# A change to a kernel

A Trainium2 kernel in raw Bass. Each change is traced through the code before it is run; then its result is given, and at the end why.

## The reference

~~~python
import numpy as np
import jax
import jax.numpy as jnp
def _softmax(x, axis=-1):
    return jax.nn.softmax(x, axis=axis)
def _gelu(x):
    return jax.nn.gelu(x, approximate=True)
def _silu(x):
    return jax.nn.silu(x)
def _sigmoid(x):
    return jax.nn.sigmoid(x)
def _layernorm(x, axis=-1, eps=1e-05):
    m = jnp.mean(x, axis=axis, keepdims=True)
    v = jnp.var(x, axis=axis, keepdims=True)
    return (x - m) / jnp.sqrt(v + eps)
def _scatter_add(tgt, idx, src, axis=0):
    return tgt.at[idx].add(src)
def _segment_sum(src, seg, n):
    return jax.ops.segment_sum(src, seg, n)
kernel_name = 'mk_xattn_seq_d1_seqx_r2_58c9fb'
def setup_inputs(seed: int=0):
    np.random.seed(seed)
    _w = jnp.asarray
    def _rec_inputs():
        import jax
        import jax.numpy as jnp
        _rk = jax.random.key(seed)
        x = -0.0003929 + 0.9999 * jax.random.normal(jax.random.fold_in(_rk, 1), (64, 512, 512), jnp.float32)
        _lenS = 512 - jax.random.randint(jax.random.fold_in(_rk, 7), (64,), 0, max(1, 512 // 4) + 1, jnp.int32)
        _lenS2 = 77 - jax.random.randint(jax.random.fold_in(_rk, 8), (64,), 0, max(1, 77 // 4) + 1, jnp.int32)
        _ctx_1024P = jax.random.normal(jax.random.fold_in(_rk, 11), (64, 16, 512), jnp.float32)
        _ctx_1024c = jax.random.dirichlet(jax.random.fold_in(_rk, 511), 0.3 * jnp.ones((16,), jnp.float32), (64, 77))
        _ctx_1024t = jnp.einsum('bsk,bkd->bsd', _ctx_1024c, _ctx_1024P)
        _ctx_1024t = _ctx_1024t * jax.lax.rsqrt(jnp.mean(jnp.square(_ctx_1024t)) + 1e-12) * 0.953939
        ctx_1024 = 2.81802e-05 + 1.00001 * (_ctx_1024t + 0.3 * jax.random.normal(jax.random.fold_in(_rk, 611), (64, 77, 512), jnp.float32))
        return (x, ctx_1024)
    x, ctx_1024 = _rec_inputs()
    def _L0_xattn_setup():
        import jax, jax.numpy as jnp
        import numpy as np
        B, SR, SF, D = (8, 1024, 1024, 512)
        key = jax.random.key(seed)
        k1, k2 = jax.random.split(key)
        H_real = jax.random.normal(k1, (B, SR, D), dtype=jnp.float32)
        H_fake = jax.random.normal(k2, (B, SF, D), dtype=jnp.float32)
        return {'H_real': H_real, 'H_fake': H_fake}
    _L0_xattn_all = _L0_xattn_setup()
    _L0_xattn_in = {k: v for k, v in _L0_xattn_all.items() if k in ()}
    del _L0_xattn_all
    return {'x': x, 'ctx_1024': ctx_1024}
def reference(x, ctx_1024):
    import jax
    import jax.numpy as jnp
    def _L0_xattn_ref(H_real, H_fake):
        import jax, jax.numpy as jnp
        import numpy as np
        B, SR, SF, D = (8, 1024, 1024, 512)
        scores = jnp.einsum('brd,bfd->brf', H_real, H_fake)
        weights = jax.nn.softmax(scores, axis=-1)
        context = jnp.einsum('brf,bfd->brd', weights, H_fake)
        return H_real + context
    x = _L0_xattn_ref(x, ctx_1024)
    return x
_drawn_inputs = setup_inputs
def setup_inputs(seed=0):
    import zlib
    import numpy as np
    out = dict(_drawn_inputs(seed))
    spreads = {}
    factors = {}
    for name, (base, spread) in spreads.items():
        noise = np.random.default_rng([zlib.crc32(name.encode()), seed]).standard_normal(out[name].shape)
        drawn = base * np.exp(spread * noise) if base else spread * noise
        out[name] = jnp.asarray(drawn.astype(out[name].dtype))
    for name, factor in factors.items():
        out[name] = (out[name] * factor).astype(out[name].dtype)
    return out
~~~

## The kernel

This version passes the check below.

~~~python
from contextlib import ExitStack
import concourse.bass as bass
from concourse import mybir
F32 = mybir.dt.float32
F32R = mybir.dt.float32r
ALU = mybir.AluOpType
ACT = mybir.ActivationFunctionType
AX = mybir.AxisListType
P = 128
UNROLL = 10
AHEAD = UNROLL - 3
DMA = 16
class Batch:
    def __init__(self, i, offset):
        assert offset >= 0
        self.index = i * UNROLL + offset
        self.slot = offset % UNROLL
        self.parity = offset % 2
        self.round = i + offset // UNROLL
        self.offset = offset
def cross_attention(nc, xT, ctxT, outT):
    B, _, C, R = xT.shape
    K = ctxT.shape[3]
    T = R // P
    assert UNROLL % 2 == 0 and 2 < AHEAD and C * R * 4 <= 4 * 2048
    PEEL = 2 + (B - 2) % UNROLL
    ROUNDS = (B - PEEL) // UNROLL
    with ExitStack() as stack:
        def sbuf(name, shape, dtype=F32):
            return stack.enter_context(nc.sbuf_tensor(name, shape, dtype))
        def psum(name, shape):
            return stack.enter_context(nc.psum_tensor(name, shape, F32))
        def semaphore(name):
            return stack.enter_context(nc.semaphore(name))
        x_sb = [sbuf(f"x_sb{s}", [P, C, R]) for s in range(UNROLL)]
        ctxT_sb = [sbuf(f"ctxT_sb{s}", [P, C, K]) for s in range(UNROLL)]
        identity = sbuf("identity", [P, P])
        neg_max = [sbuf(f"neg_max{s}", [P, T]) for s in range(2)]
        exps = [sbuf(f"exps{s}", [P, T, K]) for s in range(2)]
        row_sum = [sbuf(f"row_sum{s}", [P, T]) for s in range(2)]
        inv_sum = [sbuf(f"inv_sum{s}", [P, T]) for s in range(2)]
        probs = [sbuf(f"probs{s}", [P, T, K]) for s in range(2)]
        pT_high = [sbuf(f"pT_high{s}", [K, R], F32R) for s in range(2)]
        pT_low = [sbuf(f"pT_low{s}", [K, R], F32R) for s in range(2)]
        ctx_high = [sbuf(f"ctx_high{s}", [K, C * P], F32R) for s in range(2)]
        ctx_low = [sbuf(f"ctx_low{s}", [K, C * P], F32R) for s in range(2)]
        scores = [psum(f"scores{s}", [P, 512]) for s in range(2)]
        pT_ps = psum("pT_ps", [P, 512])
        ctx_ps = psum("ctx_ps", [P, 512])
        context = [psum(f"context{c}", [P, R]) for c in range(C)]
        x_loaded = [semaphore(f"x_loaded{s}") for s in range(UNROLL)]
        ctx_loaded = [semaphore(f"ctx_loaded{s}") for s in range(UNROLL)]
        stored = [semaphore(f"stored{s}") for s in range(UNROLL)]
        identity_zeroed = semaphore("identity_zeroed")
        identity_ready = semaphore("identity_ready")
        scores_ready = semaphore("scores_ready")
        neg_max_ready = semaphore("neg_max_ready")
        exps_ready = semaphore("exps_ready")
        inv_sum_ready = semaphore("inv_sum_ready")
        probs_ready = semaphore("probs_ready")
        pT_ready = semaphore("pT_ready")
        ctx_turned = semaphore("ctx_turned")
        pT_high_ready = semaphore("pT_high_ready")
        pT_low_ready = semaphore("pT_low_ready")
        ctx_high_ready = semaphore("ctx_high_ready")
        ctx_low_ready = semaphore("ctx_low_ready")
        context_ready = semaphore("context_ready")
        chunk_added = semaphore("chunk_added")
        def tiles(bank):
            return bank[:, 0:T * K].rearrange("p (t k) -> p t k", t=T)
        def steps(engine, step):
            for t in range(PEEL):
                step(0, t)
            with engine.Fori(0, ROUNDS) as i:
                for u in range(UNROLL):
                    step(i, PEEL + u)
            for t in range(B, B + 2):
                step(0, t)
        block = stack.enter_context(nc.Block())
        @block.sync
        def _(sp):
            def load(b):
                sp.dma_start(ctxT_sb[b.slot][:], ctxT[b.index]).then_inc(ctx_loaded[b.slot], DMA)
                sp.dma_start(x_sb[b.slot][:], xT[b.index]).then_inc(x_loaded[b.slot], DMA)
            def step(i, t):
                if t >= 2:
                    b = Batch(i, t - 2)
                    sp.wait_ge(chunk_added, b.index * C + C)
                    sp.dma_start(outT[b.index], x_sb[b.slot][:]).then_inc(stored[b.slot], DMA)
                if UNROLL <= t + AHEAD < B:
                    b = Batch(i, t + AHEAD)
                    sp.wait_ge(stored[b.slot], b.round * DMA)
                    load(b)
            for t in range(UNROLL):
                load(Batch(0, t))
            for t in range(PEEL):
                step(0, t)
            with sp.Fori(0, ROUNDS - 1) as i:
                for u in range(UNROLL):
                    step(i, PEEL + u)
            for t in range(B - UNROLL, B + 2):
                step(0, t)
            for s in range(UNROLL):
                sp.wait_ge(stored[s], len(range(s, B, UNROLL)) * DMA)
        @block.gpsimd
        def _(pool):
            nc.gpsimd.memset(identity[:], 0.0).then_inc(identity_zeroed, 1)
            pool.wait_ge(identity_zeroed, 1)
            nc.gpsimd.affine_select(out=identity[:], in_=identity[:], compare_op=ALU.not_equal, fill=1.0,
                                    base=0, pattern=[[-1, P]], channel_multiplier=1).then_inc(identity_ready, 1)
            def step(i, t):
                if t < B:
                    b = Batch(i, t)
                    pool.wait_ge(inv_sum_ready, b.index + 1)
                    if t >= 2:
                        pool.wait_ge(pT_ready, b.index - 1)
                    nc.gpsimd.tensor_tensor(probs[b.parity][:], exps[b.parity][:],
                                            inv_sum[b.parity][:].unsqueeze(2).to_broadcast([P, T, K]),
                                            ALU.mult).then_inc(probs_ready, 1)
            steps(pool, step)
        @block.tensor
        def _(pe):
            pe.wait_ge(identity_ready, 1)
            def score(b):
                pe.wait_ge(ctx_loaded[b.slot], b.round * DMA + DMA)
                pe.wait_ge(x_loaded[b.slot], b.round * DMA + DMA)
                if b.offset >= 2:
                    pe.wait_ge(exps_ready, b.index - 1)
                for t in range(T):
                    for c in range(C):
                        last = nc.tensor.matmul(tiles(scores[b.parity])[:, t, :],
                                                x_sb[b.slot][:, c, t * P:(t + 1) * P],
                                                ctxT_sb[b.slot][:, c, :], start=(c == 0), stop=(c == C - 1))
                last.then_inc(scores_ready, 1)
            def turn(b):
                if b.offset >= 1:
                    pe.wait_ge(ctx_low_ready, b.index)
                for c in range(C):
                    last = nc.tensor.transpose(ctx_ps[0:K, c * P:(c + 1) * P], ctxT_sb[b.slot][:, c, :],
                                               identity[:])
                last.then_inc(ctx_turned, 1)
                pe.wait_ge(probs_ready, b.index + 1)
                if b.offset >= 1:
                    pe.wait_ge(pT_low_ready, b.index)
                for t in range(T):
                    last = nc.tensor.transpose(pT_ps[0:K, t * P:(t + 1) * P], probs[b.parity][:, t, :],
                                               identity[:])
                last.then_inc(pT_ready, 1)
            def attend(b):
                pe.wait_ge(pT_low_ready, b.index + 1)
                pe.wait_ge(ctx_low_ready, b.index + 1)
                s = b.parity
                for c in range(C):
                    if b.offset >= 1:
                        pe.wait_ge(chunk_added, b.index * C - C + c + 1)
                    chunk = slice(c * P, (c + 1) * P)
                    nc.tensor.matmul(context[c][:], ctx_high[s][:, chunk], pT_high[s][:], start=True, stop=False)
                    nc.tensor.matmul(context[c][:], ctx_high[s][:, chunk], pT_low[s][:], start=False, stop=False)
                    nc.tensor.matmul(context[c][:], ctx_low[s][:, chunk], pT_high[s][:], start=False,
                                     stop=True).then_inc(context_ready, 1)
            def step(i, t):
                if t < B:
                    score(Batch(i, t))
                if 1 <= t < B + 1:
                    turn(Batch(i, t - 1))
                if t >= 2:
                    attend(Batch(i, t - 2))
            steps(pe, step)
        @block.scalar
        def _(act):
            def step(i, t):
                if 1 <= t < B + 1:
                    b = Batch(i, t - 1)
                    s = b.parity
                    act.wait_ge(ctx_turned, b.index + 1)
                    if t >= 3:
                        act.wait_ge(context_ready, b.index * C - C)
                    nc.scalar.activation(ctx_high[s][:], ctx_ps[0:K, :], ACT.Copy).then_inc(ctx_high_ready, 1)
                    act.wait_ge(pT_ready, b.index + 1)
                    nc.scalar.activation(pT_high[s][:], pT_ps[0:K, :], ACT.Copy).then_inc(pT_high_ready, 1)
                if t < B:
                    b = Batch(i, t)
                    s = b.parity
                    act.wait_ge(neg_max_ready, b.index + 1)
                    if t >= 2:
                        act.wait_ge(probs_ready, b.index - 1)
                    for r in range(T):
                        last = nc.scalar.activation(exps[s][:, r, :], tiles(scores[s])[:, r, :], ACT.Exp,
                                                    bias=neg_max[s][:, r:r + 1],
                                                    accum_out=row_sum[s][:, r:r + 1])
                    last.then_inc(exps_ready, 1)
            steps(act, step)
        @block.vector
        def _(dve):
            def add(b, c):
                dve.wait_ge(context_ready, b.index * C + c + 1)
                x = x_sb[b.slot][:, c, :]
                nc.vector.tensor_tensor(x, context[c][:], x, ALU.add).then_inc(chunk_added, 1)
            def low(b, bank, high, low_part, high_ready, done):
                dve.wait_ge(high_ready, b.index + 1)
                nc.vector.tensor_tensor(low_part[b.parity][:], bank[0:K, :], high[b.parity][:].bitcast(F32),
                                        ALU.subtract).then_inc(done, 1)
            def step(i, t):
                if t < B:
                    b = Batch(i, t)
                    dve.wait_ge(scores_ready, b.index + 1)
                    if t >= 2:
                        dve.wait_ge(exps_ready, b.index - 1)
                    nc.vector.tensor_reduce(neg_max[b.parity][:], tiles(scores[b.parity]), AX.X, ALU.max,
                                            negate=True).then_inc(neg_max_ready, 1)
                if 1 <= t < B + 1:
                    b = Batch(i, t - 1)
                    if t >= 3:
                        dve.wait_ge(context_ready, b.index * C - C)
                    low(b, ctx_ps, ctx_high, ctx_low, ctx_high_ready, ctx_low_ready)
                    low(b, pT_ps, pT_high, pT_low, pT_high_ready, pT_low_ready)
                if t >= 2:
                    for c in range(C):
                        add(Batch(i, t - 2), c)
                if t < B:
                    b = Batch(i, t)
                    dve.wait_ge(exps_ready, b.index + 1)
                    if t >= 2:
                        dve.wait_ge(probs_ready, b.index - 1)
                    nc.vector.reciprocal(inv_sum[b.parity][:], row_sum[b.parity][:]).then_inc(inv_sum_ready, 1)
            steps(dve, step)
def kernel(x, ctx_1024):
    import numpy as np
    import concourse.bacc as bacc
    from concourse.bass_utils import run_bass_kernel_spmd
    B, R, D = x.shape
    K = ctx_1024.shape[1]
    C = D // P
    xT = np.ascontiguousarray(np.asarray(x).reshape(B, R, C, P).transpose(0, 3, 2, 1))
    ctxT = np.ascontiguousarray(np.asarray(ctx_1024).reshape(B, K, C, P).transpose(0, 3, 2, 1))
    nc = bacc.Bacc("TRN2", target_bir_lowering=False, num_devices=1)
    xT_dram = nc.dram_tensor("xT", xT.shape, F32, kind="ExternalInput").ap()
    ctxT_dram = nc.dram_tensor("ctxT", ctxT.shape, F32, kind="ExternalInput").ap()
    outT_dram = nc.dram_tensor("outT", xT.shape, F32, kind="ExternalOutput").ap()
    cross_attention(nc, xT_dram, ctxT_dram, outT_dram)
    result = run_bass_kernel_spmd(nc, [{"xT": xT, "ctxT": ctxT}], core_ids=[0])
    outT = result.results[0]["outT"]
    return np.ascontiguousarray(outT.transpose(0, 3, 2, 1)).reshape(B, R, D)
~~~

## The check

Each version is built for the chip and then run in the instruction-level simulator with its race detector on. The run must end, and the outputs must be finite and agree with the reference within bounds. A version can fail by a data race, a semaphore race, a deadlock, NaN or inf, wrong values, a read of memory that it has not written, or a refusal by the build. The simulator fills memory that was never written with NaN and refuses most reads of bytes that still belong to an earlier tile.

## Change 1, to the kernel above

~~~diff
--- before.py
+++ after.py
@@ -8,6 +8,7 @@
 AX = mybir.AxisListType
 P = 128
 UNROLL = 10
+Q = 32
 AHEAD = UNROLL - 3
 DMA = 16
 class Batch:
@@ -22,6 +23,8 @@
     B, _, C, R = xT.shape
     K = ctxT.shape[3]
     T = R // P
+    Z = K - 2 * Q
+    assert 0 < Z and 2 * Z <= Q and R == C * P
     assert UNROLL % 2 == 0 and 2 < AHEAD and C * R * 4 <= 4 * 2048
     PEEL = 2 + (B - 2) % UNROLL
     ROUNDS = (B - PEEL) // UNROLL
@@ -39,11 +42,10 @@
         exps = [sbuf(f"exps{s}", [P, T, K]) for s in range(2)]
         row_sum = [sbuf(f"row_sum{s}", [P, T]) for s in range(2)]
         inv_sum = [sbuf(f"inv_sum{s}", [P, T]) for s in range(2)]
-        probs = [sbuf(f"probs{s}", [P, T, K]) for s in range(2)]
-        pT_high = [sbuf(f"pT_high{s}", [K, R], F32R) for s in range(2)]
-        pT_low = [sbuf(f"pT_low{s}", [K, R], F32R) for s in range(2)]
-        ctx_high = [sbuf(f"ctx_high{s}", [K, C * P], F32R) for s in range(2)]
-        ctx_low = [sbuf(f"ctx_low{s}", [K, C * P], F32R) for s in range(2)]
+        probs = [sbuf(f"probs{s}", [P, T, P]) for s in range(2)]
+        ctx_cols = [sbuf(f"ctx_cols{s}", [P, C, P]) for s in range(2)]
+        pT = [[sbuf(f"pT{s}_{n}", [P, R], F32R) for n in range(2)] for s in range(2)]
+        ctx = [[sbuf(f"ctx{s}_{n}", [P, C * P], F32R) for n in range(2)] for s in range(2)]
         scores = [psum(f"scores{s}", [P, 512]) for s in range(2)]
         pT_ps = psum("pT_ps", [P, 512])
         ctx_ps = psum("ctx_ps", [P, 512])
@@ -53,17 +55,21 @@
         stored = [semaphore(f"stored{s}") for s in range(UNROLL)]
         identity_zeroed = semaphore("identity_zeroed")
         identity_ready = semaphore("identity_ready")
+        pads_zeroed = semaphore("pads_zeroed")
         scores_ready = semaphore("scores_ready")
         neg_max_ready = semaphore("neg_max_ready")
         exps_ready = semaphore("exps_ready")
         inv_sum_ready = semaphore("inv_sum_ready")
         probs_ready = semaphore("probs_ready")
-        pT_ready = semaphore("pT_ready")
+        ctx_cols_ready = semaphore("ctx_cols_ready")
+        probs_turned = semaphore("probs_turned")
         ctx_turned = semaphore("ctx_turned")
-        pT_high_ready = semaphore("pT_high_ready")
-        pT_low_ready = semaphore("pT_low_ready")
         ctx_high_ready = semaphore("ctx_high_ready")
         ctx_low_ready = semaphore("ctx_low_ready")
+        probs_high_ready = semaphore("probs_high_ready")
+        probs_low0_ready = semaphore("probs_low0_ready")
+        probs_low_ready = semaphore("probs_low_ready")
+        probs_stacked = semaphore("probs_stacked")
         context_ready = semaphore("context_ready")
         chunk_added = semaphore("chunk_added")
         def tiles(bank):
@@ -108,19 +114,40 @@
             pool.wait_ge(identity_zeroed, 1)
             nc.gpsimd.affine_select(out=identity[:], in_=identity[:], compare_op=ALU.not_equal, fill=1.0,
                                     base=0, pattern=[[-1, P]], channel_multiplier=1).then_inc(identity_ready, 1)
-            def step(i, t):
-                if t < B:
-                    b = Batch(i, t)
+            def arrange_ctx(b):
+                cols, source = ctx_cols[b.parity], ctxT_sb[b.slot]
+                nc.gpsimd.tensor_copy(cols[:, :, 0:K], source[:])
+                nc.gpsimd.tensor_copy(cols[:, :, K:K + Z], source[:, :, 2 * Q:K])
+                nc.gpsimd.tensor_copy(cols[:, :, 3 * Q:P], source[:, :, 0:Q]).then_inc(ctx_cols_ready, 1)
+            def normalise(b):
+                scale = inv_sum[b.parity][:].unsqueeze(2)
+                for cols, keys in ((slice(0, K), slice(0, K)), (slice(K, K + Z), slice(2 * Q, K)),
+                                   (slice(3 * Q, P), slice(0, Q))):
+                    source = exps[b.parity][:, :, keys]
+                    last = nc.gpsimd.tensor_tensor(probs[b.parity][:, :, cols], source,
+                                                   scale.to_broadcast(list(source.shape)), ALU.mult)
+                last.then_inc(probs_ready, 1)
+            def step(i, t):
+                if t + 1 < B:
+                    b = Batch(i, t + 1)
+                    pool.wait_ge(ctx_loaded[b.slot], b.round * DMA + DMA)
+                    if t >= 1:
+                        pool.wait_ge(ctx_turned, b.index - 1)
+                if t < B:
+                    b = Batch(i, t)
+                    if t >= 2:
+                        pool.wait_ge(probs_turned, b.index - 1)
                     pool.wait_ge(inv_sum_ready, b.index + 1)
-                    if t >= 2:
-                        pool.wait_ge(pT_ready, b.index - 1)
-                    nc.gpsimd.tensor_tensor(probs[b.parity][:], exps[b.parity][:],
-                                            inv_sum[b.parity][:].unsqueeze(2).to_broadcast([P, T, K]),
-                                            ALU.mult).then_inc(probs_ready, 1)
+                    normalise(b)
+                if t + 1 < B:
+                    arrange_ctx(Batch(i, t + 1))
+            pool.wait_ge(ctx_loaded[0], DMA)
+            arrange_ctx(Batch(0, 0))
             steps(pool, step)
         @block.tensor
         def _(pe):
             pe.wait_ge(identity_ready, 1)
+            pe.wait_ge(pads_zeroed, 6)
             def score(b):
                 pe.wait_ge(ctx_loaded[b.slot], b.round * DMA + DMA)
                 pe.wait_ge(x_loaded[b.slot], b.round * DMA + DMA)
@@ -133,31 +160,30 @@
                                                 ctxT_sb[b.slot][:, c, :], start=(c == 0), stop=(c == C - 1))
                 last.then_inc(scores_ready, 1)
             def turn(b):
+                pe.wait_ge(ctx_cols_ready, b.index + 1)
                 if b.offset >= 1:
                     pe.wait_ge(ctx_low_ready, b.index)
                 for c in range(C):
-                    last = nc.tensor.transpose(ctx_ps[0:K, c * P:(c + 1) * P], ctxT_sb[b.slot][:, c, :],
+                    last = nc.tensor.transpose(ctx_ps[:, c * P:(c + 1) * P], ctx_cols[b.parity][:, c, :],
                                                identity[:])
                 last.then_inc(ctx_turned, 1)
                 pe.wait_ge(probs_ready, b.index + 1)
                 if b.offset >= 1:
-                    pe.wait_ge(pT_low_ready, b.index)
+                    pe.wait_ge(probs_stacked, b.index)
                 for t in range(T):
-                    last = nc.tensor.transpose(pT_ps[0:K, t * P:(t + 1) * P], probs[b.parity][:, t, :],
+                    last = nc.tensor.transpose(pT_ps[:, t * P:(t + 1) * P], probs[b.parity][:, t, :],
                                                identity[:])
-                last.then_inc(pT_ready, 1)
+                last.then_inc(probs_turned, 1)
             def attend(b):
-                pe.wait_ge(pT_low_ready, b.index + 1)
                 pe.wait_ge(ctx_low_ready, b.index + 1)
-                s = b.parity
+                pe.wait_ge(probs_stacked, b.index + 1)
                 for c in range(C):
                     if b.offset >= 1:
                         pe.wait_ge(chunk_added, b.index * C - C + c + 1)
-                    chunk = slice(c * P, (c + 1) * P)
-                    nc.tensor.matmul(context[c][:], ctx_high[s][:, chunk], pT_high[s][:], start=True, stop=False)
-                    nc.tensor.matmul(context[c][:], ctx_high[s][:, chunk], pT_low[s][:], start=False, stop=False)
-                    nc.tensor.matmul(context[c][:], ctx_low[s][:, chunk], pT_high[s][:], start=False,
-                                     stop=True).then_inc(context_ready, 1)
+                    for n in range(2):
+                        last = nc.tensor.matmul(context[c][:], ctx[b.parity][n][:, c * P:(c + 1) * P],
+                                                pT[b.parity][n][:], start=(n == 0), stop=(n == 1))
+                    last.then_inc(context_ready, 1)
             def step(i, t):
                 if t < B:
                     score(Batch(i, t))
@@ -168,16 +194,23 @@
             steps(pe, step)
         @block.scalar
         def _(act):
-            def step(i, t):
-                if 1 <= t < B + 1:
-                    b = Batch(i, t - 1)
-                    s = b.parity
-                    act.wait_ge(ctx_turned, b.index + 1)
-                    if t >= 3:
-                        act.wait_ge(context_ready, b.index * C - C)
-                    nc.scalar.activation(ctx_high[s][:], ctx_ps[0:K, :], ACT.Copy).then_inc(ctx_high_ready, 1)
-                    act.wait_ge(pT_ready, b.index + 1)
-                    nc.scalar.activation(pT_high[s][:], pT_ps[0:K, :], ACT.Copy).then_inc(pT_high_ready, 1)
+            def copy(out, in_):
+                return nc.scalar.activation(out, in_, ACT.Copy)
+            def split_high(b, t):
+                stack0, stack1 = ctx[b.parity]
+                act.wait_ge(ctx_turned, b.index + 1)
+                if t >= 3:
+                    act.wait_ge(context_ready, b.index * C - C)
+                copy(stack0[:], ctx_ps[:])
+                copy(stack1[3 * Q:P, :], ctx_ps[Q:2 * Q, :]).then_inc(ctx_high_ready, 1)
+                act.wait_ge(probs_turned, b.index + 1)
+                copy(pT[b.parity][1][:], pT_ps[:]).then_inc(probs_high_ready, 1)
+            def complete(b):
+                act.wait_ge(probs_low_ready, b.index + 1)
+                copy(pT[b.parity][0][0:K, :], pT_ps[0:K, :]).then_inc(probs_stacked, 1)
+            def step(i, t):
+                if 1 <= t < B + 1:
+                    split_high(Batch(i, t - 1), t)
                 if t < B:
                     b = Batch(i, t)
                     s = b.parity
@@ -189,17 +222,20 @@
                                                     bias=neg_max[s][:, r:r + 1],
                                                     accum_out=row_sum[s][:, r:r + 1])
                     last.then_inc(exps_ready, 1)
+                if 1 <= t < B + 1:
+                    complete(Batch(i, t - 1))
             steps(act, step)
         @block.vector
         def _(dve):
+            for s in range(2):
+                for tile in (probs[s][:, :, K + Z:3 * Q], ctx_cols[s][:, :, K + Z:3 * Q], ctx[s][1][2 * Q:3 * Q, :].bitcast(F32)):
+                    nc.vector.memset(tile, 0.0).then_inc(pads_zeroed, 1)
             def add(b, c):
                 dve.wait_ge(context_ready, b.index * C + c + 1)
                 x = x_sb[b.slot][:, c, :]
                 nc.vector.tensor_tensor(x, context[c][:], x, ALU.add).then_inc(chunk_added, 1)
-            def low(b, bank, high, low_part, high_ready, done):
-                dve.wait_ge(high_ready, b.index + 1)
-                nc.vector.tensor_tensor(low_part[b.parity][:], bank[0:K, :], high[b.parity][:].bitcast(F32),
-                                        ALU.subtract).then_inc(done, 1)
+            def low(out, value, high):
+                return nc.vector.tensor_tensor(out, value, high.bitcast(F32), ALU.subtract)
             def step(i, t):
                 if t < B:
                     b = Batch(i, t)
@@ -210,19 +246,32 @@
                                             negate=True).then_inc(neg_max_ready, 1)
                 if 1 <= t < B + 1:
                     b = Batch(i, t - 1)
+                    stack0, stack1 = ctx[b.parity]
                     if t >= 3:
                         dve.wait_ge(context_ready, b.index * C - C)
-                    low(b, ctx_ps, ctx_high, ctx_low, ctx_high_ready, ctx_low_ready)
-                    low(b, pT_ps, pT_high, pT_low, pT_high_ready, pT_low_ready)
-                if t >= 2:
-                    for c in range(C):
-                        add(Batch(i, t - 2), c)
+                    dve.wait_ge(ctx_high_ready, b.index + 1)
+                    low(stack1[0:K, :], ctx_ps[0:K, :], stack0[0:K, :]).then_inc(ctx_low_ready, 1)
+                if t >= 2:
+                    add(Batch(i, t - 2), 0)
+                if 1 <= t < B + 1:
+                    b = Batch(i, t - 1)
+                    stack0, stack1 = pT[b.parity]
+                    dve.wait_ge(probs_high_ready, b.index + 1)
+                    low(stack0[2 * Q:P, :], pT_ps[2 * Q:P, :], stack1[2 * Q:P, :]).then_inc(probs_low0_ready, 1)
+                if t >= 2:
+                    add(Batch(i, t - 2), 1)
+                if 1 <= t < B + 1:
+                    dve.wait_ge(probs_low0_ready, b.index + 1)
+                    low(stack1[3 * Q:P, :], pT_ps[Q:2 * Q, :], stack1[Q:2 * Q, :]).then_inc(probs_low_ready, 1)
                 if t < B:
                     b = Batch(i, t)
                     dve.wait_ge(exps_ready, b.index + 1)
                     if t >= 2:
                         dve.wait_ge(probs_ready, b.index - 1)
                     nc.vector.reciprocal(inv_sum[b.parity][:], row_sum[b.parity][:]).then_inc(inv_sum_ready, 1)
+                if t >= 2:
+                    for c in range(2, C):
+                        add(Batch(i, t - 2), c)
             steps(dve, step)
 def kernel(x, ctx_1024):
     import numpy as np
~~~

### Trace

**Step 1. The diff in order.**
- Constants: `Q = 32`, `Z = K - 2 * Q`, and an assert on both.
- Tiles: `probs` becomes [P, T, P]. `ctx_cols` is new. `pT` and `ctx` become two F32R stacks of 128 partitions per parity.
- Semaphores: adds `pads_zeroed`, `ctx_cols_ready`, `probs_turned`, `probs_high_ready`, `probs_low0_ready`, `probs_low_ready`, `probs_stacked`. Removes `pT_ready`, `pT_high_ready`, `pT_low_ready`.
- Pool: `arrange_ctx` for batch t+1, `normalise` in three pieces, and a prologue `arrange_ctx(Batch(0, 0))`.
- PE: a pads wait, transposes of 128 columns, and two matmuls per chunk instead of three.
- ACT: `split_high`, then the exps, then `complete`.
- DVE: six memsets, a split low part, and adds spread through the step.

**Step 2. Shapes and constants.** B = 64, C = 4, R = 512, K = 77, T = 4. Z = 13, 2Z = 26 <= 32, and R = 512 = C * P, so the asserts hold. PEEL = 2 + 62 % 10 = 4 and ROUNDS = 60 / 10 = 6. SBUF: `x_sb` takes 10 * 8192 = 81920 bytes per partition and `ctxT_sb` 10 * 1232 = 12320. The new stacks take 8 * 2048 = 16384, `probs` 4096 and `ctx_cols` 4096. With the small tiles the total is near 122 KB, far below 208 KiB. PSUM stays at eight banks.

**Step 3. Does the stacking compute the same sum?** Columns of `probs` and `ctx_cols`: 0:77 hold keys 0..76, 77:90 hold keys 64..76, 90:96 are zero, 96:128 hold keys 0..31.
- Stack 0 of `ctx` is the high part of all of that. Stack 0 of `pT` is high on 0:77 after `complete`, low of keys 64..76 on 77:90, zero on 90:96, and low of keys 0..31 on 96:128. This gives high*high for all keys and high*low for 0..31 and 64..76.
- Stack 1 of `ctx` is low on 0:77, zero on 77:96 by the memset of 64:96, and high of keys 32..63 on 96:128. Stack 1 of `pT` is high on 0:96 and low of keys 32..63 on 96:128. This gives low*high for all keys and high*low for 32..63.

Every term of the old three matmuls appears once, so the arithmetic is right.

**Step 4. Are all rows written before a matmul contracts over 128?** Rows 77:96 of `ctx[s][1]` come only from the memset. `pe.wait_ge(pads_zeroed, 6)` counts 2 * 3 increments. DVE's later write of 64:77 follows `ctx_high_ready`, which follows `ctx_turned`, which follows that PE wait. Columns 90:96 of `probs` and `ctx_cols` are memset and are disjoint from the Pool writes. No unwritten byte is found.

**Step 5. Operand legality.** Partition starts are 0, 32, 64 and 96. The low subtracts take one PSUM and one SBUF input. Pool touches only SBUF. PSUM outputs are fp32. The memset through `.bitcast(F32)` into an F32R tile feeds an F32R matmul. The Trainium skill does not say whether a builder check objects to that, so a small doubt stays open.

**Step 6. ACT and DVE on the shared banks.** ACT copies `pT_ps` and signals `probs_high_ready`. DVE reads it for low0 after that wait. low1 runs on the same engine, then gives `probs_low_ready`. ACT's `complete` waits for it before reading the bank and overwriting rows 64:77 of stack 0. PE's next transposes wait for `probs_stacked`. For `ctx_ps`, PE waits for `ctx_low_ready`, which follows ACT's two copies. No two engines meet on a bank.

**Step 7. Order across ACT and DVE at a middle step, t = 10.** DVE gives neg_max(10), low ctx(9), add(8, 0), low0(9), add(8, 1), low1(9), then waits for exps(10). ACT does split_high(9), exps(10), complete(9). exps(10) needs only neg_max(10), already given. complete(9) needs low1(9), given before DVE waits on exps. PE attend(8) needs probs_stacked 9, given in step 9. No cycle there.

**Step 8. Pool reuse of `ctx_cols`.** At step t, b = t + 1 waits for `ctx_turned` >= b.index - 1 = t, meaning batch t-1 has been transposed, which is the previous user of that parity. The reload of `ctxT_sb` follows `stored`, hence `chunk_added`, hence `ctx_cols_ready`. Ordered.

**Step 9. Does the lookahead of Pool stop at the last batch?** The guard is `if t + 1 < B`, tested in Python on the trace-time t. `steps` runs `for t in range(PEEL)`, giving t = 0..3, then `engine.Fori(0, ROUNDS)` with t = PEEL + u = 4..13 and i = 0..5, then t = 64, 65.
- First: t = 0, b = Batch(0, 1), slot 1, wait 16. Loaded by the prologue.
- Middle: i = 2, t = 8, b = Batch(2, 9), index 29, slot 9, round 2, wait 48. Three loads of slot 9 have been made or will be.
- Last trip: i = 5, u = 9, t = 13. This is real step 63. The guard tests 14 < 64 and is true, so the code is emitted for every i. b = Batch(5, 14): index 64, slot 4, round 5 + 1 = 6.

The wait is `pool.wait_ge(ctx_loaded[b.slot], b.round * DMA + DMA)` = 6 * 16 + 16 = 112.

**Step 10. Who could raise `ctx_loaded[4]` to 112?** SP loads slot 4 for batches 4, 14, 24, 34, 44, 54, six loads of 16, total 96. SP's own lookahead shortens its loop with `sp.Fori(0, ROUNDS - 1)` and unrolls `range(B - UNROLL, B + 2)` with real t, so `UNROLL <= t + AHEAD < B` excludes batch 64. Nothing else increments `ctx_loaded`. The value stops at 96.

**Step 11. What the blocked wait holds up.** It stands before `normalise(b)` for batch 63, so `probs_ready` stops at 63. PE's `turn` of batch 63 waits for `pe.wait_ge(probs_ready, b.index + 1)` = 64 and never proceeds. ACT waits for `probs_turned` 64, DVE for `probs_high_ready` 64, and SP for the last `chunk_added`. No schedule avoids this. The other engines look no further ahead than t, so their `t < B` guards agree with real step 63.

**Step 12. Weighing.** The certain fault is Pool's wait for a batch 64 that does not exist, in the last trip of the hardware loop. The F32R memset is a possible build refusal that would come earlier, but nothing printed supports it. The forecast is a hang near the end of the run.

Verdict before the run: it deadlocks (chance of passing: 3 in 100).

### Result

The version deadlocked.

~~~text
DeadlockException: Deadlock detected!
simulate(): machine quiescent with 17 timeline(s) still parked — deadlock:
  core 0 I-1290: parked on SemWait { wait: SyncWait { sync_type: semaphore, id: 137, ant_name: Some("probs_ready"), wait_mode: sem_ge_imm, wait_value: Some(64), wait_reg: None }, receive_overhead_ns: 12 }
  core 0 I-1587: parked on SemWait { wait: SyncWait { sync_type: semaphore, id: 139, ant_name: Some("probs_turned"), wait_mode: sem_ge_imm, wait_value: Some(64), wait_reg: None }, receive_overhead_ns: 8 }
  core 0 I-2024: parked on SemWait { wait: SyncWait { sync_type: semaphore, id: 147, ant_name: Some("context_ready"), wait_mode: sem_ge_imm, wait_value: Some(249), wait_reg: None }, receive_overhead_ns: 7 }
[cut]
~~~

## Trying a fix

Steps 9 and 10 find this fault: Pool awaits ctx_loaded[4] at 112, which stops at 96. The parked waits probs_ready 64, probs_turned 64 and context_ready 249 (DVE's add for batch 62, chunk 0) follow; Pool's own line is likely cut. Pool must unroll its last trip, as SP does.

~~~diff
--- before.py
+++ after.py
@@ -144,5 +144,11 @@
             pool.wait_ge(ctx_loaded[0], DMA)
             arrange_ctx(Batch(0, 0))
-            steps(pool, step)
+            for t in range(PEEL):
+                step(0, t)
+            with pool.Fori(0, ROUNDS - 1) as i:
+                for u in range(UNROLL):
+                    step(i, PEEL + u)
+            for t in range(B - UNROLL, B):
+                step(0, t)
         @block.tensor
         def _(pe):
~~~

The loop now covers steps 4 to 53 and the tail 54 to 63 with real t, so t + 1 < B drops batch 64. Batch(0, t) gives the same slot, parity and round as before, and every real batch is arranged and normalised once. Steps 64 and 65 gave Pool no work. The remaining risk is a race or wrong value in the stacks that the hang hid; the waits traced around both banks and stacks appear to order them. Chance of passing: 90 in 100.

The patched version passed the check.

The run confirms that the hang is gone and that nothing in the stacks fails behind it; the patched version was not run on a chip. The patch cures the fault and gives up no part of the change or overlap, only a shorter listing. The cause's "Pool must unroll its last trip" is too strong: it is enough that the `ctx_loaded` wait and `arrange_ctx` for batch t + 1 are not emitted for real step 63, and unrolling the last trip with its real t is one way to do that. That Pool's own line was left out was a guess, marked as likely.

## Why change 1 failed

The rule comes from the code: a guard tested in Python on t = 4..13 holds for all trips of `engine.Fori(0, ROUNDS)`, so it can let through or shut out a body for all six trips but cannot single out the real step 63. Before the change Pool used only the current batch, and SP, which looks ahead, already looped `ROUNDS - 1` times.

A chip (not run) would hang too: the Trainium skill's page on debugging hangs lists unsatisfiable semaphore waits as a cause.

The trace in hindsight. The verdict before the run was right; steps 9 and 10 decided it.

Step 11 is false in three places:
- "DVE for `probs_high_ready` 64": DVE parks earlier, in `add` of batch 62 chunk 0, as the message shows.
- "SP for the last `chunk_added`": SP stands at the store of batch 62 and needs 62 * 4 + 4 = 252, not the last value, 256.
- "The other engines look no further ahead than t": SP looks ahead by `AHEAD` = 7, and is safe through its unrolled last round, as step 10 says.

Step 7's "exps(10) needs only neg_max(10)" is false too: ACT also waits there for `probs_ready` at 9, that is for the probabilities of batch 8. Pool gives these in its step 8, so the step's finding of no cycle stands.

Step 5's doubt about the memset through `.bitcast(F32)` is settled for the build: this version was built and simulated, and the patched version keeps the line and passes.

To carry over. When an engine's step gains work for a batch later than t inside a hardware loop, evaluate its Python guard at the last trip's real index, and compare the wait value there with the number of increments that exist.
